# A change to a kernel

A Trainium2 kernel in raw Bass for eight cores. Each change is traced through the code before it is run; then its result is given, and at the end why.

## The inputs

From the reference program:

~~~python
kernel_name = 'mk_seq_preln_d1_jaxref_1024_004a15'
def setup_inputs(seed: int = 0):
    np.random.seed(seed)
    _w = jnp.asarray
    def _L0_attn_setup():
        import jax, jax.numpy as jnp
        import numpy as np
        key = jax.random.key(seed)
        ks = jax.random.split(key, 6)
        B, S, E, N, D = (2, 2048, 1024, 16, 64)
        x = jax.random.normal(ks[0], (B, S, E), dtype=jnp.float32)
        proj_weight = jax.random.normal(ks[1], (E, N, D), dtype=jnp.float32) / jnp.sqrt(float(E))
        attn_weight = jax.random.normal(ks[2], (N, D, D), dtype=jnp.float32) * 0.02
        value_weight = jax.random.normal(ks[3], (N, D, D), dtype=jnp.float32) * 0.02
        lim = 1.0 / np.sqrt(E)
        out_w = jax.random.uniform(ks[4], (E, E), dtype=jnp.float32, minval=-lim, maxval=lim)
        out_b = jax.random.uniform(ks[5], (E,), dtype=jnp.float32, minval=-lim, maxval=lim)
        return {'x': x, 'proj_weight': proj_weight, 'attn_weight': attn_weight, 'value_weight': value_weight, 'out_w': out_w, 'out_b': out_b}
    _L0_attn_in = _L0_attn_setup()
    def _L0_ffn_setup():
        import jax, jax.numpy as jnp
        import numpy as np
        HIDDEN = 1024
        INNER = 4096
        def _weight_quant(w):
            scale = 1.0 / jnp.clip(jnp.mean(jnp.abs(w)), 1e-05)
            wq = jnp.clip(jnp.round(w * scale), -1.0, 1.0) / scale
            return w + jax.lax.stop_gradient(wq - w)
        def _act_quant(x):
            scale = 127.0 / jnp.clip(jnp.max(jnp.abs(x), axis=-1, keepdims=True), 1e-05)
            xq = jnp.clip(jnp.round(x * scale), -128.0, 127.0) / scale
            return x + jax.lax.stop_gradient(xq - x)
        def _bitlinear(x, w):
            return jnp.einsum('bsi,oi->bso', _act_quant(x), _weight_quant(w))
        key = jax.random.key(seed)
        k0, k1, k2, k3 = jax.random.split(key, 4)
        x = jax.random.normal(k0, (4, 2048, HIDDEN), dtype=jnp.float32)
        w_gate = jax.random.normal(k1, (INNER, HIDDEN), dtype=jnp.float32) / np.sqrt(HIDDEN)
        w_up = jax.random.normal(k2, (INNER, HIDDEN), dtype=jnp.float32) / np.sqrt(HIDDEN)
        w_down = jax.random.normal(k3, (HIDDEN, INNER), dtype=jnp.float32) / np.sqrt(INNER)
        return {'x': x, 'w_gate': w_gate, 'w_up': w_up, 'w_down': w_down}
    _L0_ffn_in = _L0_ffn_setup()
    _d = {
        "L0_attn_x": _L0_attn_in["x"],
        "L0_attn_proj_weight": _L0_attn_in["proj_weight"],
        "L0_attn_attn_weight": _L0_attn_in["attn_weight"],
        "L0_attn_value_weight": _L0_attn_in["value_weight"],
        "L0_attn_out_w": _L0_attn_in["out_w"],
        "L0_attn_out_b": _L0_attn_in["out_b"],
        "L0_ffn_w_gate": _L0_ffn_in["w_gate"],
        "L0_ffn_w_up": _L0_ffn_in["w_up"],
        "L0_ffn_w_down": _L0_ffn_in["w_down"],
    }
    _x0 = _d["L0_attn_x"]
    _d["L0_attn_x"] = jax.random.normal(jax.random.fold_in(jax.random.key(seed), 1), (4, 4096, 1024), dtype=_x0.dtype)
    del _x0
    return _d
~~~

## The kernel

This version passes the check below.

~~~python
import numpy as np
import concourse.bass as bass
import concourse.mybir as mybir
from concourse.bass_utils import run_bass_kernel_spmd
from contextlib import ExitStack
F32 = mybir.dt.float32
BF16 = mybir.dt.bfloat16
F8 = mybir.dt.float8e4
ALU = mybir.AluOpType
AFT = mybir.ActivationFunctionType
AX = mybir.AxisListType
M23 = 1.5 * 2.0**23
S, E = 4096, 1024
SEQ = 2048
INNER = 4096
NP = 8
NB = 8
NT = 32
NRC = 32
NBK = 32
NIT = NBK * NRC
NBT = NIT // 2
NTT = SEQ // 128
NIB = INNER // 512
NCH = 24
FIRST = ([("q", 0, k) for k in range(4)] +
         [("ws",), ("v", 0, 0), ("mht",), ("v", 0, 1), ("mhb",), ("v", 0, 2),
          ("mt", 0), ("mb", 0)])
JOB_AFTER = {t: ("v", 0, 3 + t) for t in range(5)}
for _p in range(1, NP):
    _jobs = ([("q", _p, k) for k in range(4)] + [("mt", _p), ("mb", _p)] +
             [("v", _p, k) for k in range(8)])
    for _k, _j in enumerate(_jobs):
        JOB_AFTER[64 * (_p - 1) + 6 + 4 * _k] = _j
JOB_NO = {j: i for i, j in enumerate(FIRST + [JOB_AFTER[t] for t in sorted(JOB_AFTER)])}
def stored_before(s):
    return sum(1 for u in range(s) if u % 8 >= 2 and u % 4 == s % 4)
def tile_after(s):
    if s < 0 or s % 2:
        return None
    r = 4 * (s // 8 + 1) + (s % 8) // 2
    return r if r < NT else None
TR_NO = {("x", 0): 0}
for _i in range(NTT + 1):
    if _i + 1 < NTT:
        TR_NO["x", _i + 1] = len(TR_NO)
    if _i >= 1:
        for _c in range(4):
            TR_NO["g", _i - 1, _c] = len(TR_NO)
def build_program():
    nc = bass.Bass("TRN2", target_bir_lowering=False)
    x_full = nc.dram_tensor("x_full", [S, E], F32, kind="ExternalInput").ap()
    pw_h = nc.dram_tensor("pw", [E, E], F32, kind="ExternalInput").ap()
    awp_h = nc.dram_tensor("awp", [8 * 128, 64], F32, kind="ExternalInput").ap()
    vwp_h = nc.dram_tensor("vwp", [8 * 128, 64], F32, kind="ExternalInput").ap()
    owT_h = nc.dram_tensor("owT", [E, E], F32, kind="ExternalInput").ap()
    ob_h = nc.dram_tensor("ob", [1, E], F32, kind="ExternalInput").ap()
    wgT_h = nc.dram_tensor("wgT", [E, INNER], F32, kind="ExternalInput").ap()
    wuT_h = nc.dram_tensor("wuT", [E, INNER], F32, kind="ExternalInput").ap()
    wdT_h = nc.dram_tensor("wdT", [INNER, E], F32, kind="ExternalInput").ap()
    id32_h = nc.dram_tensor("id32", [128, 128], F32, kind="ExternalInput").ap()
    idbf_h = nc.dram_tensor("idbf", [128, 128], BF16, kind="ExternalInput").ap()
    msk_h = nc.dram_tensor("msk", [8, 16], F32, kind="ExternalInput").ap()
    y_h = nc.dram_tensor("y", [SEQ, E], F32, kind="ExternalOutput").ap()
    h_d = nc.dram_tensor("h_d", [NP, 128, 2, S], BF16, kind="Internal").ap()
    at_d = nc.dram_tensor("at_d", [NTT, 128, NP, 2, 128], BF16, kind="Internal").ap()
    rc_d = nc.dram_tensor("rc_d", [NBK, 2, 512], F32, kind="Internal").ap()
    wgq_h = nc.dram_tensor("wgq", [128, NIB, 8, 512], F8, kind="Internal").ap()
    wuq_h = nc.dram_tensor("wuq", [128, NIB, 8, 512], F8, kind="Internal").ap()
    wdq_h = nc.dram_tensor("wdq", [128, 32, E], F8, kind="Internal").ap()
    def w_chunk(c):
        if c < 8:
            return wgT_h[c * 128:(c + 1) * 128, :]
        if c < 16:
            return wuT_h[(c - 8) * 128:(c - 7) * 128, :]
        if c < 24:
            return wdT_h[(c - 16) * 512:(c - 15) * 512, :].rearrange("(t q) n -> q t n", q=128)
        return owT_h[(c - 24) * 512:(c - 23) * 512, :].rearrange("(t q) n -> q t n", q=128)
    es = ExitStack()
    sem = lambda n: es.enter_context(nc.semaphore(n))
    def alloc(st, n, s, d):
        return st.enter_context(nc.sbuf_tensor(n, s, d))
    def psum(st, n, d=F32, w=512):
        return st.enter_context(nc.psum_tensor(n, [128, w], d))
    id32 = alloc(es, "id32s", [128, 128], F32)
    idb = alloc(es, "idb", [128, 128], BF16)
    ones32 = alloc(es, "ones32", [128, 128], F32)
    onesb = alloc(es, "onesb", [128, 32], BF16)
    msk = alloc(es, "msks", [8, 16], F32)
    eps_t = alloc(es, "eps_t", [128, 1], F32)
    asum = alloc(es, "asum", [128, 48], F32)
    asum3 = alloc(es, "asum3", [128, 3], F32)
    wbar = alloc(es, "wbar", [128, 3], F32)
    sw = alloc(es, "sw", [128, 3], F32)
    m23 = alloc(es, "m23", [128, 2], F32)
    mhp = alloc(es, "mhp", [128, NP, NB], F32)
    mh = alloc(es, "mh", [128, NP], F32)
    mhB = alloc(es, "mhB", [128, 16], F32)
    mx = alloc(es, "mx", [8, 2], F32)
    mrhs = alloc(es, "mrhs", [8, 16], F32)
    mq = alloc(es, "mq", [128, 4], F32)
    bn = alloc(es, "bn", [128, 2, 12], F32)
    mv = alloc(es, "mv", [128, 2, 2], F32)
    sd = alloc(es, "sd", [128, 2], F32)
    rs = alloc(es, "rs", [128, 2], F32)
    cb = alloc(es, "cb", [128, 2, 8], F32)
    t16 = alloc(es, "t16", [128, 16], F32)
    rcp = alloc(es, "rcp", [128, 8], F32)
    at = ExitStack()
    raw = alloc(at, "raw", [128, 2, 4096], F32)
    hb = alloc(at, "hb", [128, 2, 2, S], BF16)
    bd = alloc(at, "bd", [128, 4, NP, 128], BF16)
    hst = alloc(at, "hst", [128, 4, 2, 512], BF16)
    with ExitStack() as p1:
        xa = alloc(p1, "xa", [128, 4, E], F32)
        lnt = alloc(p1, "lnt", [128, 2, E], F32)
        lhi = alloc(p1, "lhi", [128, 2, E], BF16)
        llo = alloc(p1, "llo", [128, 2, E], BF16)
        lnT_hi = alloc(p1, "lnT_hi", [128, 2, 8, 512], BF16)
        lnT_lo = alloc(p1, "lnT_lo", [128, 2, 8, 512], BF16)
        pw_hi = alloc(p1, "pw_hi", [128, 8, E], BF16)
        pw_lo = alloc(p1, "pw_lo", [128, 8, E], BF16)
        bdf = alloc(p1, "bdf", [128, 2, NP, 128], F32)
        pth = [psum(p1, f"pth{i}", BF16, 1024) for i in range(2)]
        ptl = [psum(p1, f"ptl{i}", BF16, 1024) for i in range(2)]
        ph = [psum(p1, f"ph{i}") for i in range(4)]
    with ExitStack() as p2:
        vv = [alloc(p2, "vv0", [128, 2, NRC, 128], BF16)]
        qq = [alloc(p2, "qq0", [128, 2, SEQ], BF16)]
        ow_hi = alloc(p2, "ow_hi", [128, NP, E], BF16)
        ow_lo = alloc(p2, "ow_lo", [128, NP, E], BF16)
        vv.append(alloc(p2, "vv1", [128, 2, NRC, 128], BF16))
        qq.append(alloc(p2, "qq1", [128, 2, SEQ], BF16))
        w32 = alloc(p2, "w32", [128, 4, 1024], F32)
        wlo = alloc(p2, "wlo", [128, 4, 1024], BF16)
        qb = alloc(p2, "qb", [128, 2, 4096], F8)
        sums = alloc(p2, "sums", [128, 512], F32)
        rbc = alloc(p2, "rbc", [128, 512], F32)
        at32 = alloc(p2, "at32", [128, 512], F32)
        ahl = alloc(p2, "ahl", [128, 4, 2, 128], BF16)
        ps = [psum(p2, f"ps{i}") for i in range(4)]
        psm = psum(p2, "psm")
        av1 = psum(p2, "av1")
        av0 = psum(p2, "av0")
        pm = psum(p2, "pm")
    av = [av0, av1]
    at.close()
    ff = ExitStack()
    f_wg = alloc(ff, "f_wg", [128, NIB, 8, 512], F8)
    f_wu = alloc(ff, "f_wu", [128, NIB, 8, 512], F8)
    f_gq = alloc(ff, "f_gq", [128, INNER], BF16)
    f_gT = alloc(ff, "f_gT", [128, INNER], BF16)
    atl = alloc(ff, "atl", [128, 2, NP, 2, 128], BF16)
    xr = alloc(ff, "xr", [128, 2, E], F32)
    obb = alloc(ff, "obb", [128, E], F32)
    f_xT = alloc(ff, "f_xT", [128, 2, E], BF16)
    alloc(ff, "ow_kept", [128, 2, NP, E], BF16)
    xr2 = alloc(ff, "xr2", [128, 2, E], F32)
    f_d = alloc(ff, "f_d", [128, E], F32)
    f_xq = alloc(ff, "f_xq", [128, E], BF16)
    f_sg = alloc(ff, "f_sg", [128, 2, 512], F32)
    f_bn = alloc(ff, "f_bn", [128, 12], F32)
    f_mv = alloc(ff, "f_mv", [128, 2], F32)
    f_c = alloc(ff, "f_c", [128, 8], F32)
    f_sc = alloc(ff, "f_sc", [128, 2, 4], F32)
    f_mx = alloc(ff, "f_mx", [128, 16], F32)
    f_fo = alloc(ff, "f_fo", [128, 2], F32)
    f_gu = alloc(ff, "f_gu", [128, INNER], F32)
    f_wd = alloc(ff, "f_wd", [128, 32, E], F8)
    pf_g = [psum(ff, f"pf_g{i}") for i in range(2)]
    pf_u = [psum(ff, f"pf_u{i}") for i in range(2)]
    pf_t = [psum(ff, f"pf_t{i}", BF16, 1024) for i in range(2)]
    pf_d = [psum(ff, f"pf_d{i}") for i in range(2)]
    ff.close()
    def x_row(i):
        return (xr if i % 4 < 2 else xr2)[:, i % 2, :]
    d_c = sem("d_c"); v_c = sem("v_c"); d_bd = sem("d_bd"); g_bd0 = sem("g_bd0")
    g_bd = sem("g_bd")
    d_xa = [sem(f"d_xa{i}") for i in range(4)]
    d_pw = [sem(f"d_pw{i}") for i in range(8)]
    a_pw = sem("a_pw"); g_pw = sem("g_pw")
    v_var = sem("v_var"); a_std = sem("a_std"); v_ln = sem("v_ln"); a_hi = sem("a_hi")
    v_lo = sem("v_lo"); t_tr = sem("t_tr"); a_ht = sem("a_ht"); v_lt = sem("v_lt")
    t_h = sem("t_h"); a_hh = sem("a_hh"); v_hl = sem("v_hl")
    d_hs = [sem(f"d_hs{i}") for i in range(4)]
    d_raw = [sem("d_raw0"), sem("d_raw1")]; a_wa = sem("a_wa")
    v_as = sem("v_as"); v_mh = sem("v_mh"); t_ms = sem("t_ms"); v_ms = sem("v_ms")
    d_hb = [sem("d_hb0"), sem("d_hb1")]
    t_s = sem("t_s"); a_e = sem("a_e"); v_wl = sem("v_wl"); t_av = sem("t_av")
    v_sm = sem("v_sm"); d_t = sem("d_t"); v_rc = sem("v_rc")
    d_rs = sem("d_rs"); d_rb = sem("d_rb"); v_at = sem("v_at")
    g_ah = sem("g_ah"); d_ah = sem("d_ah")
    a_tq = sem("a_tq"); g_ow = sem("g_ow"); o_wq = [sem("o_wq0"), sem("o_wq1")]
    d_ob = sem("d_ob"); d_x = [sem(f"d_x{i}") for i in range(4)]; g_xb = sem("g_xb")
    d_atl = [sem("d_atl0"), sem("d_atl1")]
    f_op = sem("f_op"); f_x1 = sem("f_x1")
    d_wg = [sem(f"d_wg{i}") for i in range(NIB)]
    d_wu = [sem(f"d_wu{i}") for i in range(NIB)]
    d_wd = [sem(f"d_wd{i}") for i in range(4)]
    f_var = sem("f_var"); f_std = sem("f_std"); f_xqd = sem("f_xqd")
    f_tr = sem("f_tr"); f_te = sem("f_te")
    f_g = sem("f_g"); f_si = sem("f_si"); f_u = sem("f_u"); f_gud = sem("f_gud")
    f_gqd = sem("f_gqd"); f_dn = sem("f_dn"); f_y = sem("f_y")
    d_y = [sem(f"d_y{i}") for i in range(4)]
    job_bank = {("v", 0, 0): psm, ("v", 0, 1): av1, ("v", 0, 2): av0}
    for k in range(4):
        job_bank["q", 0, k] = ps[k]
    pm_before, last = {}, None
    for j in JOB_NO:
        if j not in job_bank:
            pm_before[j] = last
            last = j
    def h_part(s, l):
        if s % 8 < 2:
            return hb[:, s % 8, l, (s // 8) * 512:(s // 8 + 1) * 512]
        return hst[:, s % 4, l, :]
    blk = es.enter_context(nc.Block())
    @blk.sync
    def _(sy):
        def load_x(r):
            if r >= 4:
                sy.wait_ge(v_ln, r - 3)
            sy.dma_start(out=xa[:, r % 4, :],
                         in_=x_full[r * 128:(r + 1) * 128, :]).then_inc(d_xa[r % 4], 16)
        sy.dma_start(out=idb[:], in_=idbf_h).then_inc(d_c, 16)
        for r in range(4):
            load_x(r)
        for o in (0, 512):
            for k in range(8):
                sy.dma_start(out=raw[:, k // 4, (k % 4) * E + o:(k % 4) * E + o + 512],
                             in_=pw_h[k * 128:(k + 1) * 128, o:o + 512]).then_inc(d_pw[k], 16)
        sy.dma_start(out=id32[:], in_=id32_h).then_inc(d_c, 16)
        sy.dma_start(out=msk[:], in_=msk_h).then_inc(d_c, 16)
        sy.wait_ge(g_bd0, 1)
        for k, src in ((0, awp_h), (1, vwp_h)):
            sv = src.rearrange("(p t d) e -> t d p e", p=NP, t=2)
            for t in range(2):
                sy.dma_start(out=bdf[64 * t:64 * t + 64, k, :, 64 * t:64 * t + 64],
                             in_=sv[t]).then_inc(d_bd, 16)
        for s in range(-1, 64):
            if tile_after(s + 1) is not None:
                r = tile_after(s + 1)
                if r == 4:
                    load_x(4)
                    load_x(5)
                if r + 2 < NT:
                    load_x(r + 2)
            if s >= 8 and s % 2 == 0 and (s - 8) // 2 < NCH:
                c = (s - 8) // 2
                if c < 2:
                    sy.wait_ge(a_pw, 16)
                    sy.wait_ge(g_pw, 16)
                else:
                    sy.wait_ge(a_wa, 2 * c - 2)
                sy.dma_start(out=raw[:, c % 2, :], in_=w_chunk(c)).then_inc(d_raw[c % 2], 16)
        def load_hb(p):
            sy.dma_start(out=hb[:, p % 2], in_=h_d[p]).then_inc(d_hb[p % 2], 16)
        def load_raw(c):
            if c < 2:
                sy.wait_ge(a_wa, 48)
            elif c < NCH + 2:
                sy.wait_ge(a_tq, c - 1)
            sy.dma_start(out=raw[:, c % 2, :], in_=w_chunk(c)).then_inc(d_raw[c % 2], 16)
        load_raw(0)
        load_raw(1)
        for n in range(NBK):
            if n == 28:
                sy.wait_ge(g_ow, 2)
                sy.wait_ge(o_wq[0], 16 * NCH // 2)
                sy.wait_ge(o_wq[1], 16 * NCH // 2)
                for ib in range(NIB):
                    sy.dma_start(out=f_wg[:, ib], in_=wgq_h[:, ib]).then_inc(d_wg[ib], 16)
            if n == 29:
                sy.wait_ge(t_s, 2 * 128 * 7)
                sy.wait_ge(t_av, 64 * 7)
                for ib in range(4):
                    sy.dma_start(out=f_wu[:, ib], in_=wuq_h[:, ib]).then_inc(d_wu[ib], 16)
                sy.dma_start(out=obb[:], in_=ob_h.partition_broadcast(128)).then_inc(d_ob, 16)
            if n == 30:
                sy.wait_ge(d_ah, 16 * 29)
                for i in range(2):
                    sy.dma_start(out=x_row(i),
                                 in_=x_full[i * 128:(i + 1) * 128, :]).then_inc(d_x[i], 16)
                    sy.dma_start(out=atl[:, i], in_=at_d[i]).then_inc(d_atl[i], 16)
            sy.wait_ge(v_sm, n + 1)
            for g in range(4):
                sy.dma_start(out=t16[:, 4 * g:4 * g + 4],
                             in_=sums[32 * g:32 * g + 1, :]).then_inc(d_t, 16)
            if n % 4 == 3 and (n + 1) // 4 + 1 < NP:
                p = (n + 1) // 4
                sy.wait_ge(t_s, 2 * 128 * p)
                for k in range(4):
                    sy.wait_ge(d_hs[k], 16 * stored_before(64 + k))
                load_hb(p + 1)
            if n == NBK - 1:
                sy.wait_ge(t_s, 2 * NIT)
                for ib in range(4, NIB):
                    sy.dma_start(out=f_wu[:, ib], in_=wuq_h[:, ib]).then_inc(d_wu[ib], 16)
                sy.wait_ge(t_av, NBT)
                for i in range(2, 4):
                    sy.dma_start(out=x_row(i),
                                 in_=x_full[i * 128:(i + 1) * 128, :]).then_inc(d_x[i], 16)
            sy.wait_ge(v_rc, n + 1)
            if n:
                sy.wait_ge(v_at, n)
            sy.dma_start(out=rc_d[n].rearrange("h (q c) -> q h c", c=4),
                         in_=rcp[:].rearrange("q (h c) -> q h c", h=2)
                         ).then_inc(d_rs, 16)
            sy.wait_ge(d_rs, 16 * (n + 1))
            for hx in range(2):
                sy.dma_start(out=rbc[64 * hx:64 * hx + 64, :],
                             in_=rc_d[n, hx:hx + 1, :].partition_broadcast(64)
                             ).then_inc(d_rb, 16)
            if n + 2 < NCH + 2:
                load_raw(n + 2)
        sy.wait_ge(g_ah, NBK)
        sy.wait_ge(d_ah, 16 * NBK)
        for k in range(4):
            sy.dma_start(out=f_wd[:, 8 * k:8 * (k + 1)],
                         in_=wdq_h[:, 8 * k:8 * (k + 1)]).then_inc(d_wd[k], 16)
        for i in range(2, NTT):
            if i >= 4:
                sy.wait_ge(d_y[i % 4], 16 * (i // 4))
                sy.dma_start(out=x_row(i),
                             in_=x_full[i * 128:(i + 1) * 128, :]).then_inc(d_x[i % 4], 16)
            sy.wait_ge(f_op, 2 * (i - 1))
            sy.dma_start(out=atl[:, i % 2], in_=at_d[i]).then_inc(d_atl[i % 2], 16)
    @blk.gpsimd
    def _(gp):
        gp.memset(bdf[:], 0.0)
        gp.drain().then_inc(g_bd0, 1)
        for u in range(16):
            k, o = u % 8, (u // 8) * 512
            gp.wait_ge(a_pw, u + 1)
            gp.tensor_tensor(pw_lo[:, k, o:o + 512],
                             raw[:, k // 4, (k % 4) * E + o:(k % 4) * E + o + 512],
                             pw_hi[:, k, o:o + 512], ALU.subtract).then_inc(g_pw, 1)
        gp.wait_ge(d_bd, 64)
        for k in range(2):
            gp.tensor_copy(bd[:, 2 * k], bdf[:, k])
        gp.drain()
        for k in range(2):
            gp.tensor_tensor(bd[:, 2 * k + 1], bdf[:, k], bd[:, 2 * k], ALU.subtract)
        gp.drain().then_inc(g_bd, 1)
        for s in range(64):
            b, p = s // 8, s % 8
            if p < 2:
                continue
            gp.wait_ge(v_hl, s + 1)
            gp.dma_start(out=h_d[p, :, :, b * 512:(b + 1) * 512],
                         in_=hst[:, s % 4]).then_inc(d_hs[s % 4], 16)
        def store_ternary(c):
            m, k = c // 8, c % 2
            gp.wait_ge(a_tq, c + 1)
            if c < 16:
                dst = (wgq_h, wuq_h)[m][:, :, c % 8, :]
                gp.dma_start(out=dst, in_=qb[:, k, :].rearrange("q (b n) -> q b n", n=512)
                             ).then_inc(o_wq[k], 16)
            else:
                t0 = 4 * (c - 16)
                gp.dma_start(out=wdq_h[:, t0:t0 + 4, :],
                             in_=qb[:, k, :].rearrange("q (b n) -> q b n", n=E)
                             ).then_inc(o_wq[k], 16)
        def split_ow(c):
            k, t0 = c % 2, 4 * (c - NCH)
            gp.wait_ge(d_raw[k], 16 * (NCH // 2 + c // 2 + 1))
            buf = raw[:, k, :].rearrange("q (t n) -> q t n", n=E)
            for t in range(4):
                for e in (0, 512):
                    gp.tensor_copy(ow_hi[:, t0 + t, e:e + 512], buf[:, t, e:e + 512])
                    gp.drain()
                    gp.tensor_tensor(ow_lo[:, t0 + t, e:e + 512], buf[:, t, e:e + 512],
                                     ow_hi[:, t0 + t, e:e + 512], ALU.subtract)
            gp.drain().then_inc(g_ow, 1)
        def x_bias(i):
            gp.wait_ge(d_x[i % 4], 16 * (i // 4 + 1))
            gp.tensor_tensor(x_row(i), x_row(i), obb[:], ALU.add).then_inc(g_xb, 1)
        for n in range(NBK):
            p, sc = n // 4, n % 4
            if n < NCH:
                store_ternary(n)
            elif n < NCH + 2:
                split_ow(n)
            if n == NBK - 1:
                gp.wait_ge(d_ob, 16)
                x_bias(0)
                x_bias(1)
            gp.wait_ge(v_at, n + 1)
            if n:
                gp.wait_ge(d_ah, 16 * n)
            a32 = at32[:].rearrange("q (t c) -> q t c", c=128)
            gp.tensor_copy(ahl[:, :, 0, :], a32)
            gp.drain()
            gp.tensor_tensor(ahl[:, :, 1, :], a32, ahl[:, :, 0, :], ALU.subtract)
            gp.drain().then_inc(g_ah, 1)
            gp.dma_start(out=at_d[4 * sc:4 * sc + 4, :, p].rearrange("t q l c -> q t (l c)"),
                         in_=ahl[:].rearrange("q t l c -> q t (l c)")
                         ).then_inc(d_ah, 16)
        x_bias(2)
        x_bias(3)
        for i in range(NTT):
            gp.wait_ge(f_y, 2 * (i + 1))
            gp.dma_start(out=y_h[i * 128:(i + 1) * 128, :],
                         in_=x_row(i)).then_inc(d_y[i % 4], 16)
            if i + 4 < NTT:
                x_bias(i + 4)
        for k in range(4):
            gp.wait_ge(d_y[k], 16 * 4)
    @blk.tensor
    def _(te):
        def transpose_tile(r):
            k = r % 2
            te.wait_ge(v_lo, r + 1)
            if r >= 2:
                te.wait_ge(a_ht, r - 1)
                te.wait_ge(v_lt, r - 1)
            for c in range(8):
                te.transpose(pth[k][:, c * 128:(c + 1) * 128],
                             lhi[:, k, c * 128:(c + 1) * 128], idb[:])
            for c in range(8):
                mm = te.transpose(ptl[k][:, c * 128:(c + 1) * 128],
                                  llo[:, k, c * 128:(c + 1) * 128], idb[:])
            mm.then_inc(t_tr, 1)
        def job(kind, p=0, k=0):
            j = (kind, p, k)[:{"q": 3, "v": 3, "mt": 2, "mb": 2}.get(kind, 1)]
            if j not in job_bank:
                if pm_before[j] is not None:
                    te.wait_ge(v_ms, JOB_NO[pm_before[j]] + 1)
            elif kind == "q":
                te.wait_ge(a_ht, NT)
                te.wait_ge(v_lt, NT)
            out = job_bank.get(j, pm)
            h = hb[:, p % 2]
            if kind == "q":
                if p == 0:
                    te.wait_ge(g_bd, 1)
                    te.wait_ge(v_hl, 57)
                elif k == 0 and p >= 2:
                    te.wait_ge(d_hb[p % 2], 16 * (p // 2))
                for i, (al, hl) in enumerate(((0, 0), (0, 1), (1, 0))):
                    mm = te.matmul(out[:], bd[:, al, p, :], h[:, hl, k * 512:(k + 1) * 512],
                                   start=(i == 0), stop=(i == 2))
            elif kind == "v":
                for c in range(4):
                    rc = 4 * k + c
                    for i, (hl, vl) in enumerate(((0, 2), (0, 3), (1, 2))):
                        mm = te.matmul(out[:, c * 128:(c + 1) * 128],
                                       h[:, hl, rc * 128:(rc + 1) * 128], bd[:, vl, p, :],
                                       start=(i == 0), stop=(i == 2))
            elif kind == "mt":
                te.wait_ge(v_ms, JOB_NO["q", p, 3] + 1)
                mm = te.transpose(pm[0:4, 0:128], mq[:], id32[:])
            elif kind == "mb":
                mm = te.matmul(pm[:, 0:8], ones32[0:4, :], mrhs[0:4, 0:8],
                               start=True, stop=True)
            elif kind == "ws":
                te.wait_ge(v_as, 1)
                mm = te.matmul(pm[:, 0:3], ones32[:], asum3[:], start=True, stop=True)
            elif kind == "mht":
                te.wait_ge(v_mh, 1)
                mm = te.transpose(pm[0:8, 0:128], mh[:], id32[:])
            else:
                mm = te.matmul(pm[:, 0:16], ones32[0:8, :], mrhs[:], start=True, stop=True)
            mm.then_inc(t_ms, 1)
        te.wait_ge(d_c, 48)
        for r in range(4):
            transpose_tile(r)
        for s in range(64):
            b, p = s // 8, s % 8
            if p == 0:
                te.wait_ge(a_ht, 4 * b + 4)
                te.wait_ge(v_lt, 4 * b + 4)
            if s >= 4:
                te.wait_ge(v_hl, s - 3)
            for j, (w, l) in enumerate(((pw_hi, lnT_hi), (pw_hi, lnT_lo), (pw_lo, lnT_hi))):
                for c in range(8):
                    if s == 0 and j == 0:
                        te.wait_ge(a_pw, c + 1)
                    if s == 0 and j == 2:
                        te.wait_ge(g_pw, c + 1)
                    if s == 4 and j == 0 and c == 0:
                        te.wait_ge(g_pw, 16)
                    mm = te.matmul(ph[s % 4][:], w[:, c, p * 128:(p + 1) * 128],
                                   l[:, b % 2, c, :], start=(j == 0 and c == 0),
                                   stop=(j == 2 and c == 7))
            mm.then_inc(t_h, 1)
            if tile_after(s) is not None:
                transpose_tile(tile_after(s))
            if 57 <= s < 61:
                job("q", 0, s - 57)
        te.wait_ge(v_hl, 64)
        for j in FIRST[4:]:
            job(*j)
        def scores(it):
            p, sc, rc = it // 128, (it // 32) % 4, it % 32
            if it % 128 == 0:
                te.wait_ge(v_ms, JOB_NO["v", p, 7 if p else 2] + 1)
            if it >= 2:
                te.wait_ge(a_e, 2 * (it - 1))
            h, q = hb[:, p % 2], qq[p % 2]
            for j, (hl, ql) in enumerate(((0, 0), (0, 1), (1, 0))):
                for hx in range(2):
                    mm = te.matmul(ps[2 * (it % 2) + hx][:],
                                   h[64 * hx:64 * hx + 64, hl, rc * 128:(rc + 1) * 128],
                                   q[64 * hx:64 * hx + 64, ql, sc * 512:(sc + 1) * 512],
                                   start=(j == 0), stop=(j == 2), tile_position=(64 * hx, 0))
                    if j == 2:
                        mm.then_inc(t_s, 1)
        w16 = w32.bitcast(BF16)
        def value(it, w, vl, first=False, last=False):
            n, rc, v = it // 32, it % 32, vv[(it // 128) % 2]
            for hx in range(2):
                te.matmul(av[n % 2][64 * hx:64 * hx + 64, :], v[:, vl, rc, 64 * hx:64 * hx + 64],
                          w[hx], start=(first and rc == 0), stop=(last and rc == 31),
                          tile_position=(0, 64 * hx))
        def batch(t):
            n, its = t // 16, (2 * t, 2 * t + 1)
            whi = [[w16[:, it % 4, 1024 * hx + 1:1024 * (hx + 1):2] for hx in range(2)]
                   for it in its]
            wl = [[wlo[:, it % 4, 512 * hx:512 * (hx + 1)] for hx in range(2)] for it in its]
            if t % 16 == 0 and n >= 2:
                te.wait_ge(v_at, n - 1)
            if 6 <= t < 16 and t % 2 == 0:
                te.wait_ge(v_ms, JOB_NO["v", 0, t // 2] + 1)
            for i, it in enumerate(its):
                te.wait_ge(a_e, 2 * it + 2)
                value(it, whi[i], 0, first=True)
                value(it, whi[i], 1)
            for i, it in enumerate(its):
                te.wait_ge(v_wl, it + 1)
                value(it, wl[i], 0, last=True)
            if t % 16 == 0 and n:
                te.wait_ge(v_sm, n)
            for i, it in enumerate(its):
                for g, w in enumerate((whi[i][0], wl[i][0], whi[i][1], wl[i][1])):
                    mm = te.matmul(psm[32 * g:32 * g + 32, :], onesb[:], w,
                                   start=(it % 32 == 0), stop=(it % 32 == 31),
                                   tile_position=(0, 32 * g))
            mm.then_inc(t_av, 1)
        scores(0)
        scores(1)
        for t in range(NBT):
            if t + 1 < NBT:
                scores(2 * t + 2)
                scores(2 * t + 3)
            batch(t)
            if t in JOB_AFTER:
                job(*JOB_AFTER[t])
        def out_proj(i):
            te.wait_ge(d_atl[i % 2], 16 * (i // 2 + 1))
            for eh in range(2):
                if i == 0:
                    te.wait_ge(v_at, NBK - 1)
                    te.wait_ge(v_ms, len(JOB_NO))
                    te.wait_ge(g_ow, 2)
                else:
                    te.wait_ge(f_x1, 2 * (i - 1) + eh + 1)
                    if i >= 3:
                        te.wait_ge(f_y, 2 * (i - 3) + eh + 1)
                for j, (al, o) in enumerate(((0, ow_hi), (0, ow_lo), (1, ow_hi))):
                    for p in range(NP):
                        mm = te.matmul(pf_d[eh][:], atl[:, i % 2, p, al, :],
                                       o[:, p, eh * 512:(eh + 1) * 512],
                                       start=(j == 0 and p == 0), stop=(j == 2 and p == 7))
                mm.then_inc(f_op, 1)
        def x_transpose(i):
            k = TR_NO["x", i]
            te.wait_ge(f_xqd, i + 1)
            if k >= 2:
                te.wait_ge(f_te, k - 1)
            else:
                te.wait_ge(v_sm, NBK)
                te.wait_ge(v_at, NBK)
            for c in range(8):
                mm = te.transpose(pf_t[k % 2][:, c * 128:(c + 1) * 128],
                                  f_xq[:, c * 128:(c + 1) * 128], idb[:])
            mm.then_inc(f_tr, 1)
        out_proj(0)
        for i in range(NTT + 1):
            if i + 1 < NTT:
                out_proj(i + 1)
            if i == 0:
                x_transpose(0)
            if i < NTT:
                te.wait_ge(f_te, TR_NO["x", i] + 1)
                for ib in range(NIB):
                    n = i * NIB + ib
                    if i == 0:
                        te.wait_ge(d_wg[ib], 16)
                    if n >= 2:
                        te.wait_ge(f_si, n - 1)
                    for c in range(8):
                        mm = te.matmul(pf_g[n % 2][:], f_xT[:, i % 2, c * 128:(c + 1) * 128],
                                       f_wg[:, ib, c], start=(c == 0), stop=(c == 7))
                    mm.then_inc(f_g, 1)
                    if i == 0:
                        te.wait_ge(d_wu[ib], 16)
                    if n >= 2:
                        te.wait_ge(f_gud, n - 1)
                    for c in range(8):
                        mm = te.matmul(pf_u[n % 2][:], f_xT[:, i % 2, c * 128:(c + 1) * 128],
                                       f_wu[:, ib, c], start=(c == 0), stop=(c == 7))
                    mm.then_inc(f_u, 1)
            if i + 1 < NTT:
                x_transpose(i + 1)
            if i >= 1:
                j = i - 1
                for c in range(4):
                    k = TR_NO["g", j, c]
                    te.wait_ge(f_gqd, 4 * j + c + 1)
                    te.wait_ge(f_te, k - 1)
                    for ic in range(8):
                        o = c * 1024 + ic * 128
                        mm = te.transpose(pf_t[k % 2][:, ic * 128:(ic + 1) * 128],
                                          f_gq[:, o:o + 128], idb[:])
                    mm.then_inc(f_tr, 1)
                for eh in range(2):
                    te.wait_ge(f_x1, 2 * min(j + 2, NTT - 1) + eh + 1)
                    if j:
                        te.wait_ge(f_y, 2 * (j - 1) + eh + 1)
                    for ic in range(32):
                        if eh == 0 and ic % 8 == 0:
                            te.wait_ge(f_te, TR_NO["g", j, ic // 8] + 1)
                            if j == 0:
                                te.wait_ge(d_wd[ic // 8], 16)
                        mm = te.matmul(pf_d[eh][:], f_gT[:, ic * 128:(ic + 1) * 128],
                                       f_wd[:, ic, eh * 512:(eh + 1) * 512],
                                       start=(ic == 0), stop=(ic == 31))
                    mm.then_inc(f_dn, 1)
    @blk.scalar
    def _(ac):
        def split_pw(u):
            k, o = u % 8, (u // 8) * 512
            ac.wait_ge(d_pw[k], 16 * (u // 8 + 1))
            ac.copy(pw_hi[:, k, o:o + 512],
                    raw[:, k // 4, (k % 4) * E + o:(k % 4) * E + o + 512]).then_inc(a_pw, 1)
        def std_hi(r):
            k = r % 2
            ac.wait_ge(v_var, r + 1)
            ac.activation(sd[:, k:k + 1], mv[:, k, 1:2], AFT.Sqrt, bias=eps_t[:, 0:1],
                          scale=1.0).then_inc(a_std, 1)
            ac.wait_ge(v_ln, r + 1)
            if r >= 2:
                ac.wait_ge(t_tr, r - 1)
            ac.copy(lhi[:, k, :], lnt[:, k, :]).then_inc(a_hi, 1)
        def tile_hi(r):
            b, t = r // 4, r % 4
            ac.wait_ge(t_tr, r + 1)
            ac.copy(lnT_hi[:, b % 2, :, t * 128:(t + 1) * 128],
                    pth[r % 2][:].rearrange("q (c n) -> q c n", n=128)).then_inc(a_ht, 1)
        ac.wait_ge(v_c, 1)
        for r in range(4):
            std_hi(r)
            if r:
                tile_hi(r - 1)
        tile_hi(3)
        for u in range(16):
            split_pw(u)
        for s in range(-1, 64):
            if tile_after(s + 1) is not None:
                std_hi(tile_after(s + 1))
            if s < 0:
                continue
            ac.wait_ge(t_h, s + 1)
            if s % 8 >= 2 and stored_before(s):
                ac.wait_ge(d_hs[s % 4], 16 * stored_before(s))
            ac.copy(h_part(s, 0), ph[s % 4][:]).then_inc(a_hh, 1)
            if tile_after(s) is not None:
                tile_hi(tile_after(s))
            if 12 <= s < 60:
                u = s - 12
                c, o = u // 2, (u % 2) * 2048
                ac.wait_ge(d_raw[c % 2], 16 * (c // 2 + 1))
                buf = raw[:, c % 2, o:o + 2048]
                ac.activation(buf, buf, AFT.Abs, accum_out=asum[:, u:u + 1]).then_inc(a_wa, 1)
        for it in range(NIT):
            p, sc = it // 128, (it // 32) % 4
            for hx in range(2):
                if it % 128 == 0 and hx == 0:
                    ac.wait_ge(v_ms, JOB_NO["mb", p] + 1)
                ac.wait_ge(t_s, 2 * it + hx + 1)
                if it >= 4:
                    ac.wait_ge(t_av, it // 2 - 1)
                ac.activation(w32[:, it % 4, 512 * hx:512 * (hx + 1)],
                              ps[2 * (it % 2) + hx][:], AFT.Exp,
                              bias=cb[:, p % 2, 2 * sc + hx:2 * sc + hx + 1],
                              scale=1.0 / 64).then_inc(a_e, 1)
            if it % 4 == 3 and it // 32 < NCH:
                c, u = it // 32, (it % 32) // 4
                buf = raw[:, c % 2, (u % 4) * 1024:(u % 4 + 1) * 1024]
                if u == 0:
                    ac.wait_ge(d_raw[c % 2], 16 * (NCH // 2 + c // 2 + 1))
                if u < 4:
                    ac.activation(buf, buf, AFT.Identity, bias=m23[:, 0:1],
                                  scale=sw[:, c // 8:c // 8 + 1])
                    if u == 3:
                        ac.drain()
                else:
                    if u == 4 and c >= 2:
                        ac.wait_ge(o_wq[c % 2], 16 * (c // 2))
                    ac.activation(qb[:, c % 2, (u - 4) * 1024:(u - 3) * 1024], buf, AFT.Sign,
                                  bias=m23[:, 1:2], scale=1.0, saturate=False)
                    if u == 7:
                        ac.drain().then_inc(a_tq, 1)
        def std(i):
            ac.wait_ge(f_var, i + 1)
            ac.activation(f_c[:, 0:1], f_mv[:, 1:2], AFT.Sqrt, bias=eps_t[:, 0:1],
                          scale=1.0).then_inc(f_std, 1)
        def x_evac(i):
            k = TR_NO["x", i]
            ac.wait_ge(f_tr, k + 1)
            if i >= 2:
                ac.wait_ge(f_u, (i - 1) * NIB)
            ac.copy(f_xT[:, i % 2, :], pf_t[k % 2][:]).then_inc(f_te, 1)
        std(0)
        x_evac(0)
        for i in range(NTT + 1):
            if i < NTT:
                for ib in range(NIB):
                    n = i * NIB + ib
                    ac.wait_ge(f_g, n + 1)
                    if n >= 2:
                        ac.wait_ge(f_gud, n - 1)
                    ac.activation(f_sg[:, n % 2, :], pf_g[n % 2][:], AFT.Silu,
                                  scale=f_sc[:, i % 2, 0:1]).then_inc(f_si, 1)
                    if ib == 1 and i + 1 < NTT:
                        std(i + 1)
            if i + 1 < NTT:
                x_evac(i + 1)
            if i >= 1:
                j = i - 1
                for c in range(4):
                    k = TR_NO["g", j, c]
                    ac.wait_ge(f_tr, k + 1)
                    if j:
                        ac.wait_ge(f_dn, 2 * j)
                    ac.copy(f_gT[:, c * 1024:(c + 1) * 1024], pf_t[k % 2][:]).then_inc(f_te, 1)
    @blk.vector
    def _(v):
        v.memset(eps_t[:], 1e-5)
        v.memset(m23[:, 0:1], M23)
        v.memset(m23[:, 1:2], -M23)
        v.memset(onesb[:], 1.0)
        v.memset(ones32[:], 1.0)
        v.drain().then_inc(v_c, 1)
        def norm(r):
            k = r % 2
            v.wait_ge(d_xa[r % 4], 16 * (r // 4 + 1))
            v.bn_stats(bn[:, k, 0:6], xa[:, r % 4, 0:512])
            v.bn_stats(bn[:, k, 6:12], xa[:, r % 4, 512:1024])
            v.drain()
            v.bn_aggr(mv[:, k, :], bn[:, k, :])
            v.drain().then_inc(v_var, 1)
            v.wait_ge(a_std, r + 1)
            v.reciprocal(rs[:, k:k + 1], sd[:, k:k + 1])
            v.drain()
            if r >= 2:
                v.wait_ge(a_hi, r - 1)
            v.tensor_scalar(lnt[:, k, :], xa[:, r % 4, :], mv[:, k, 0:1], rs[:, k:k + 1],
                            ALU.subtract, ALU.mult)
            v.drain().then_inc(v_ln, 1)
        def norm_lo(r):
            k = r % 2
            v.wait_ge(a_hi, r + 1)
            if r >= 2:
                v.wait_ge(t_tr, r - 1)
            v.tensor_tensor(llo[:, k, :], lnt[:, k, :], lhi[:, k, :],
                            ALU.subtract).then_inc(v_lo, 1)
        def tile_lo(r):
            b, t = r // 4, r % 4
            v.wait_ge(t_tr, r + 1)
            v.tensor_copy(lnT_lo[:, b % 2, :, t * 128:(t + 1) * 128],
                          ptl[r % 2][:].rearrange("q (c n) -> q c n", n=128)).then_inc(v_lt, 1)
        def maxima(np_):
            v.reduce_max(mx[0:np_, :], pm[0:np_, 0:128].rearrange("q (t d) -> q t d", t=2),
                         axis=AX.X)
            v.drain()
            mr = mrhs[0:np_, 0:2 * np_].rearrange("q (j t) -> q t j", t=2)
            mk = msk[0:np_, 0:2 * np_].rearrange("q (j t) -> q t j", t=2)
            for t in range(2):
                v.tensor_scalar(mr[:, t, :], mk[:, t, :], mx[0:np_, t:t + 1], None, ALU.mult)
        def job(kind, p=0, k=0):
            j = (kind, p, k)[:{"q": 3, "v": 3, "mt": 2, "mb": 2}.get(kind, 1)]
            v.wait_ge(t_ms, JOB_NO[j] + 1)
            bank = job_bank.get(j, pm)
            if kind == "v":
                src = bank[:].rearrange("q (c n) -> q c n", n=128)
                hi = vv[p % 2][:, 0, 4 * k:4 * k + 4, :]
                v.tensor_copy(hi, src)
                v.drain()
                v.tensor_tensor(vv[p % 2][:, 1, 4 * k:4 * k + 4, :], src, hi, ALU.subtract)
            elif kind == "q":
                hi = qq[p % 2][:, 0, k * 512:(k + 1) * 512]
                v.tensor_copy(hi, bank[:])
                v.reduce_max(mq[:, k:k + 1], bank[:], axis=AX.X, apply_absolute_value=True)
                v.drain()
                v.tensor_tensor(qq[p % 2][:, 1, k * 512:(k + 1) * 512], bank[:], hi,
                                ALU.subtract)
            elif kind == "mt":
                maxima(4)
            elif kind == "mb":
                src = pm[:, 0:8].rearrange("q (j t) -> q t j", t=2)
                to = cb[:, p % 2, :].rearrange("q (j t) -> q t j", t=2)
                for t in range(2):
                    v.tensor_scalar(to[:, t, :], src[:, t, :],
                                    mhB[:, 2 * p + t:2 * p + t + 1], None, ALU.mult)
            elif kind == "ws":
                v.tensor_scalar(wbar[:], pm[:, 0:3], 1.0 / (E * INNER), 1e-5,
                                ALU.mult, ALU.max)
                v.drain()
                v.reciprocal(sw[:], wbar[:])
            elif kind == "mht":
                maxima(8)
            else:
                v.tensor_scalar(mhB[:], pm[:, 0:16], -1.01, None, ALU.mult)
            v.drain().then_inc(v_ms, 1)
        for r in range(4):
            norm(r)
            norm_lo(r)
            if r:
                tile_lo(r - 1)
        tile_lo(3)
        for s in range(-1, 64):
            r = tile_after(s + 1)
            if r is not None:
                norm(r)
            if s >= 0:
                b, p = s // 8, s % 8
                v.wait_ge(a_hh, s + 1)
                v.reduce_max(mhp[:, p, b:b + 1], h_part(s, 0), axis=AX.X,
                             apply_absolute_value=True)
                v.tensor_tensor(h_part(s, 1), ph[s % 4][:], h_part(s, 0),
                                ALU.subtract).then_inc(v_hl, 1)
            if r is not None:
                norm_lo(r)
            if tile_after(s) is not None:
                tile_lo(tile_after(s))
            if 58 <= s < 62:
                job("q", 0, s - 58)
        v.wait_ge(a_wa, 48)
        v.reduce_sum(asum3[:], asum[:].rearrange("q (m c) -> q m c", m=3), axis=AX.X)
        v.drain().then_inc(v_as, 1)
        v.reduce_max(mh[:], mhp[:], axis=AX.X)
        v.drain().then_inc(v_mh, 1)
        for j in FIRST[4:]:
            job(*j)
        w16 = w32.bitcast(BF16)
        def low(it):
            k = it % 4
            v.wait_ge(a_e, 2 * it + 2)
            if it >= 4:
                v.wait_ge(t_av, it // 2 - 1)
            v.tensor_tensor(wlo[:, k, :], w32[:, k, :], w16[:, k, 1::2],
                            ALU.subtract).then_inc(v_wl, 1)
        def sums_out(n):
            v.wait_ge(t_av, 16 * n + 16)
            v.tensor_copy(sums[:], psm[:]).then_inc(v_sm, 1)
        def recips(n):
            v.wait_ge(d_t, 64 * (n + 1))
            tv = t16[:].rearrange("q (h l c) -> q h l c", h=2, l=2)
            rv = rcp[:].rearrange("q (h c) -> q h c", h=2)
            v.tensor_tensor(rv, tv[:, :, 0, :], tv[:, :, 1, :], ALU.add)
            v.drain()
            v.reciprocal(rcp[:], rcp[:])
            v.drain().then_inc(v_rc, 1)
        def normed(n):
            v.wait_ge(d_rb, 32 * (n + 1))
            if n:
                v.wait_ge(g_ah, n)
            v.tensor_tensor(at32[:], av[n % 2][:], rbc[:],
                            ALU.mult).then_inc(v_at, 1)
        for t in range(NBT):
            n, bt = t // 16, t % 16
            low(2 * t)
            low(2 * t + 1)
            if n and bt == 0:
                sums_out(n - 1)
            if n and bt == 3:
                recips(n - 1)
            if n and bt == 7:
                normed(n - 1)
            if t - 1 in JOB_AFTER:
                job(*JOB_AFTER[t - 1])
        def x_one(i):
            v.wait_ge(g_xb, i + 1)
            for eh in range(2):
                v.wait_ge(f_op, 2 * i + eh + 1)
                xd = x_row(i)[:, eh * 512:(eh + 1) * 512]
                v.tensor_tensor(xd, xd, pf_d[eh][:], ALU.add).then_inc(f_x1, 1)
            v.drain()
        def stats(i):
            if i:
                v.wait_ge(f_std, i)
            xt = x_row(i)
            v.bn_stats(f_bn[:, 0:6], xt[:, 0:512])
            v.bn_stats(f_bn[:, 6:12], xt[:, 512:1024])
            v.drain()
            v.bn_aggr(f_mv[:], f_bn[:])
            v.drain().then_inc(f_var, 1)
            v.tensor_scalar(f_d[:], xt, f_mv[:, 0:1], None, ALU.subtract)
            v.drain()
            v.reduce_max(f_c[:, 1:2], f_d[:], axis=AX.X, apply_absolute_value=True)
        def quant_rows(i):
            k = i % 2
            v.wait_ge(f_std, i + 1)
            v.reciprocal(f_c[:, 2:3], f_c[:, 0:1])
            v.drain()
            v.tensor_scalar(f_c[:, 3:4], f_c[:, 1:2], f_c[:, 2:3], 1e-5, ALU.mult, ALU.max)
            v.drain()
            v.tensor_scalar(f_sc[:, k, 0:1], f_c[:, 3:4], wbar[:, 0:1], 1.0 / 127,
                            ALU.mult, ALU.mult)
            v.tensor_scalar(f_sc[:, k, 1:2], f_c[:, 3:4], wbar[:, 1:2], 1.0 / 127,
                            ALU.mult, ALU.mult)
            v.reciprocal(f_c[:, 4:5], f_c[:, 3:4])
            v.drain()
            v.tensor_scalar(f_c[:, 5:6], f_c[:, 4:5], f_c[:, 2:3], 127.0, ALU.mult, ALU.mult)
            v.drain()
            v.tensor_scalar(f_d[:], f_d[:], f_c[:, 5:6], M23, ALU.mult, ALU.add)
            v.drain()
            if i:
                v.wait_ge(f_tr, TR_NO["x", i - 1] + 1)
            v.tensor_scalar(f_xq[:], f_d[:], -M23, None, ALU.add).then_inc(f_xqd, 1)
        def result(j):
            for eh in range(2):
                v.wait_ge(f_dn, 2 * j + eh + 1)
                xd = x_row(j)[:, eh * 512:(eh + 1) * 512]
                v.scalar_tensor_tensor(xd, pf_d[eh][:], f_fo[:, j % 2:j % 2 + 1], xd,
                                       ALU.mult, ALU.add).then_inc(f_y, 1)
        sums_out(NBK - 1)
        recips(NBK - 1)
        x_one(0)
        stats(0)
        normed(NBK - 1)
        quant_rows(0)
        for i in range(NTT):
            if i >= 2:
                result(i - 2)
            if i + 1 < NTT:
                x_one(i + 1)
            for ib in range(NIB):
                n = i * NIB + ib
                gu = f_gu[:, ib * 512:(ib + 1) * 512]
                v.wait_ge(f_u, n + 1)
                v.wait_ge(f_si, n + 1)
                v.tensor_tensor(gu, f_sg[:, n % 2, :], pf_u[n % 2][:],
                                ALU.mult).then_inc(f_gud, 1)
                v.drain()
                v.reduce_max(f_mx[:, ib:ib + 1], gu, axis=AX.X, apply_absolute_value=True)
                if ib == 0 and i + 1 < NTT:
                    stats(i + 1)
                if ib == 2 and i + 1 < NTT:
                    quant_rows(i + 1)
            v.drain()
            k = i % 2
            v.reduce_max(f_mx[:, 8:9], f_mx[:, 0:8], axis=AX.X)
            v.drain()
            v.tensor_scalar(f_mx[:, 9:10], f_mx[:, 8:9], f_sc[:, k, 1:2], 1e-5,
                            ALU.mult, ALU.max)
            v.drain()
            v.reciprocal(f_mx[:, 10:11], f_mx[:, 9:10])
            v.tensor_scalar(f_fo[:, k:k + 1], f_mx[:, 9:10], wbar[:, 2:3], 1.0 / 127,
                            ALU.mult, ALU.mult)
            v.drain()
            v.tensor_scalar(f_mx[:, 11:12], f_mx[:, 10:11], f_sc[:, k, 1:2], 127.0,
                            ALU.mult, ALU.mult)
            v.drain()
            for c in range(4):
                gc = f_gu[:, c * 1024:(c + 1) * 1024]
                v.tensor_scalar(gc, gc, f_mx[:, 11:12], M23, ALU.mult, ALU.add)
                v.drain()
                if i:
                    v.wait_ge(f_tr, TR_NO["g", i - 1, c] + 1)
                v.tensor_scalar(f_gq[:, c * 1024:(c + 1) * 1024], gc, -M23, None,
                                ALU.add).then_inc(f_gqd, 1)
        result(NTT - 2)
        result(NTT - 1)
    es.close()
    return nc
def kernel(L0_attn_x, L0_attn_proj_weight, L0_attn_attn_weight,
           L0_attn_value_weight, L0_attn_out_w, L0_attn_out_b,
           L0_ffn_w_gate, L0_ffn_w_up, L0_ffn_w_down):
    import ml_dtypes
    x = np.asarray(L0_attn_x, np.float32)
    pw = np.ascontiguousarray(np.asarray(L0_attn_proj_weight, np.float32)
                              .reshape(E, E))
    aw = np.ascontiguousarray(np.asarray(L0_attn_attn_weight, np.float32)
                              .reshape(8 * 128, 64))
    vw = np.ascontiguousarray(np.asarray(L0_attn_value_weight, np.float32)
                              .reshape(8 * 128, 64))
    owT = np.ascontiguousarray(np.asarray(L0_attn_out_w, np.float32).T)
    ob = np.ascontiguousarray(np.asarray(L0_attn_out_b, np.float32)
                              .reshape(1, E))
    wgT = np.ascontiguousarray(np.asarray(L0_ffn_w_gate, np.float32).T)
    wuT = np.ascontiguousarray(np.asarray(L0_ffn_w_up, np.float32).T)
    wdT = np.ascontiguousarray(np.asarray(L0_ffn_w_down, np.float32).T)
    id32 = np.eye(128, dtype=np.float32)
    idbf = np.eye(128, dtype=ml_dtypes.bfloat16)
    msk = np.ascontiguousarray(np.repeat(np.eye(8, dtype=np.float32), 2, axis=1))
    nc = build_program()
    in_maps = []
    for c in range(8):
        b, sh = c // 2, c % 2
        xr = np.ascontiguousarray(np.roll(x[b], -2048 * sh, axis=0))
        in_maps.append(dict(x_full=xr, pw=pw, awp=aw, vwp=vw, owT=owT, ob=ob,
                            wgT=wgT, wuT=wuT, wdT=wdT, id32=id32, idbf=idbf, msk=msk))
    res = run_bass_kernel_spmd(nc, in_maps, core_ids=list(range(8)))
    y = np.empty((4, S, E), np.float32)
    for c in range(8):
        b, sh = c // 2, c % 2
        y[b, 2048 * sh:2048 * (sh + 1), :] = res.results[c]["y"]
    return y
~~~

## The check

Each version is built for the chip and then run in the instruction-level simulator with its race detector on. The run must end, and the outputs must be finite and agree with the reference within bounds. A version can fail by a data race, a semaphore race, a deadlock, NaN or inf, wrong values, a read of memory that it has not written, or a refusal by the build. The simulator fills memory that was never written with NaN and refuses most reads of bytes that still belong to an earlier tile.

## Change 1, to the kernel above

~~~diff
--- before.py
+++ after.py
@@ -174,10 +174,10 @@
     ff.close()
     def x_row(i):
         return (xr if i % 4 < 2 else xr2)[:, i % 2, :]
-    d_c = sem("d_c"); v_c = sem("v_c"); d_bd = sem("d_bd"); g_bd0 = sem("g_bd0")
+    d_id = sem("d_id"); d_c = sem("d_c"); v_c = sem("v_c"); d_bd = sem("d_bd"); g_bd0 = sem("g_bd0")
     g_bd = sem("g_bd")
     d_xa = [sem(f"d_xa{i}") for i in range(4)]
-    d_pw = [sem(f"d_pw{i}") for i in range(8)]
+    d_pw = [sem(f"d_pw{i}") for i in range(16)]
     a_pw = sem("a_pw"); g_pw = sem("g_pw")
     v_var = sem("v_var"); a_std = sem("a_std"); v_ln = sem("v_ln"); a_hi = sem("a_hi")
     v_lo = sem("v_lo"); t_tr = sem("t_tr"); a_ht = sem("a_ht"); v_lt = sem("v_lt")
@@ -222,13 +222,13 @@
                 sy.wait_ge(v_ln, r - 3)
             sy.dma_start(out=xa[:, r % 4, :],
                          in_=x_full[r * 128:(r + 1) * 128, :]).then_inc(d_xa[r % 4], 16)
-        sy.dma_start(out=idb[:], in_=idbf_h).then_inc(d_c, 16)
+        sy.dma_start(out=idb[:], in_=idbf_h).then_inc(d_id, 16)
         for r in range(4):
             load_x(r)
         for o in (0, 512):
             for k in range(8):
                 sy.dma_start(out=raw[:, k // 4, (k % 4) * E + o:(k % 4) * E + o + 512],
-                             in_=pw_h[k * 128:(k + 1) * 128, o:o + 512]).then_inc(d_pw[k], 16)
+                             in_=pw_h[k * 128:(k + 1) * 128, o:o + 512]).then_inc(d_pw[k + o // 64], 16)
         sy.dma_start(out=id32[:], in_=id32_h).then_inc(d_c, 16)
         sy.dma_start(out=msk[:], in_=msk_h).then_inc(d_c, 16)
         sy.wait_ge(g_bd0, 1)
@@ -462,7 +462,7 @@
             else:
                 mm = te.matmul(pm[:, 0:16], ones32[0:8, :], mrhs[:], start=True, stop=True)
             mm.then_inc(t_ms, 1)
-        te.wait_ge(d_c, 48)
+        te.wait_ge(d_id, 16)
         for r in range(4):
             transpose_tile(r)
         for s in range(64):
@@ -489,6 +489,7 @@
             if 57 <= s < 61:
                 job("q", 0, s - 57)
         te.wait_ge(v_hl, 64)
+        te.wait_ge(d_c, 32)
         for j in FIRST[4:]:
             job(*j)
         def scores(it):
@@ -631,7 +632,7 @@
     def _(ac):
         def split_pw(u):
             k, o = u % 8, (u // 8) * 512
-            ac.wait_ge(d_pw[k], 16 * (u // 8 + 1))
+            ac.wait_ge(d_pw[u], 16)
             ac.copy(pw_hi[:, k, o:o + 512],
                     raw[:, k // 4, (k % 4) * E + o:(k % 4) * E + o + 512]).then_inc(a_pw, 1)
         def std_hi(r):
~~~

### Trace

1. The hunks in order.
 - Semaphore list: `d_id` is added. `d_pw` grows from 8 to 16 entries. `d_c` stays.
 - Sync: the `idb` load now increments `d_id`, not `d_c`.
 - Sync: the `pw` loads into `raw` increment `d_pw[k + o // 64]`, not `d_pw[k]`.
 - Tensor, start: `te.wait_ge(d_c, 48)` becomes `te.wait_ge(d_id, 16)`.
 - Tensor, after the 64 `ph` groups: `te.wait_ge(d_c, 32)` is added before `for j in FIRST[4:]`.
 - Scalar, `split_pw`: the wait becomes `ac.wait_ge(d_pw[u], 16)`.
 - No buffer, bank, shape or compute operand changes.

2. Semaphore space. The old list counts as follows: 19 through `g_pw`, 37 through `a_wa`, 59 through `o_wq`, 69 through `f_x1`, 89 through `d_wd`, 105 through `d_y`. The change adds 1 + 8, giving 114. The Trainium skill's overview gives 256 hardware semaphores per core, of which some are reserved; there is still room. The names `d_id` and `d_pw8` to `d_pw15` collide with none in the list.

3. `idb`. The writer is `sy.dma_start(out=idb[:], in_=idbf_h).then_inc(d_id, 16)`, the first instruction of the sync stream, with no wait before it. Its only readers are on the tensor engine: `transpose_tile`, `x_transpose`, and the `f_gq` transposes. All follow `te.wait_ge(d_id, 16)` in program order. Only one DMA increments `d_id`, so 16 cannot be reached by a mixture. The DMA page says only the full 16 means that all the data landed, and 16 is what is waited for. This read is covered.

4. `d_pw` indexing. The loop is `for o in (0, 512): for k in range(8)`.
 - o=0, k=0: index 0 + 0 = 0. o=0, k=7: index 7.
 - o=512: 512 // 64 = 8, so k=0 gives 8, k=3 gives 11, k=7 gives 15.
 - Reader: `k, o = u % 8, (u // 8) * 512`. u=0 gives (0,0); u=11 gives (3,512); u=15 gives (7,512). Thus index = k + 8·(o/512) = u in every case.
 Each semaphore gets exactly one increment of 16, and `ac.wait_ge(d_pw[u], 16)` asks for exactly that DMA. The slices agree too: both sides use `raw[:, k // 4, (k % 4) * E + o : ... + 512]`; for u=11 that is slot 0, columns 3584 to 4095. The wait is now bound to its own half even if two halves are in flight together.

5. Does any other place still use `d_pw` with the old counts? The gpsimd `pw_lo` loop waits on `a_pw, u + 1`, and sync's reload of `raw` waits on `a_pw, 16` and `g_pw, 16`. Neither names `d_pw`. The chain for `raw` is DMA u, then the ACT copy u, then `a_pw` = u+1, then the gpsimd subtract, and the reload at s=8 (c=0) follows both 16s. The tensor waits at s=0 (`a_pw, c + 1`, `g_pw, c + 1`) cover the first halves, enough for p=0 to 3, whose columns end at 512. At s=4, `g_pw, 16` covers the second halves, and since gpsimd had itself waited for each `a_pw`, `pw_hi` is covered as well.

6. `d_c` now gets two increments, from `id32` and `msk`, for a total of 32. Are any other waits on `d_c` printed? Only the tensor engine's. `wait_ge(d_c, 32)` demands both full counts, so a mixed 16 cannot pass it.

7. Question: is `id32` read before the new wait? Readers are `te.transpose(pm[0:4, 0:128], mq[:], id32[:])` in "mt" and `te.transpose(pm[0:8, 0:128], mh[:], id32[:])` in "mht". Jobs issued inside the s loop are `job("q", 0, s - 57)` for s = 57 to 60, that is k = 0 to 3. Their branch uses `bd` and `hb` only. FIRST[4:] begins at ("ws",) and contains "mht" and ("mt",0). All other "mt" jobs come from `JOB_AFTER`, with the earliest at t=6+16=22 for p=1, after the wait. Every `id32` read therefore follows the wait on the same queue.

8. Question: is `msk` ordered for the vector engine, which has no `d_c` wait at all? It is read only in `maxima`, called for "mht" and "mt". Each call follows `v.wait_ge(t_ms, JOB_NO[j] + 1)`. JOB_NO of "mht" is 6, so the wait is for 7. The tensor engine reaches increment 5 and up only after `te.wait_ge(d_c, 32)`, and `mm.then_inc(t_ms, 1)` is attached to the engine instruction. DMA → tensor wait → `t_ms` → vector: the order is complete. The vector q jobs at s = 58 to 61 do not touch `msk`.

9. Question: did the old 48 wait order anything else by chance? With it gone, transposes may start while `pw` loads still run.
 - The first transposes read `lhi` and `llo` behind `te.wait_ge(v_lo, r + 1)`; the vector engine had waited `a_hi, r + 1` before `llo`, so both are written.
 - They write `pth`/`ptl`, four banks apart from `ph0` to `ph3`. For r=2, 3 the waits `a_ht, r - 1` and `v_lt, r - 1` protect reuse.
 - `ones32` is written by vector memsets with `v.drain()`, and read in "ws" after `v_as`, itself a later vector signal. It never depended on `d_c`.
 - `bd` is read in the q jobs after `g_bd, 1`, and `bdf`'s loads have their own `d_bd, 64`.
 Nothing is left uncovered by the earlier start.

10. Deadlock. `d_id` needs only the first sync instruction. `id32` and `msk` are issued before `sy.wait_ge(g_bd0, 1)`; ahead of them stand four `load_x` calls with r < 4, which have no wait, and the 16 `pw` loads, also without one. So `d_c` reaches 32 independently of the tensor engine. The added wait sits after `v_hl, 64`, and nothing that satisfies it depends on later tensor work. On ACT, `d_pw[u]` follows sixteen unconditional DMAs. No cycle arises.

11. Weighing. No fault turned up. The riskiest moved access is the vector engine's `msk` read in `maxima`, which now rests on the later tensor wait. It is closed by `te.wait_ge(d_c, 32)` before `for j in FIRST[4:]`, together with `v.wait_ge(t_ms, JOB_NO[j] + 1)`. The values computed are the same as before. The forecast is that this version will pass.

Verdict before the run: it passes the check (chance of passing: 96 in 100).

### Result

The version passed the check. It also gave the right result on a Trainium2 chip.

## Why change 1 passed

A near version failed with a semaphore race:

~~~text
SemaphoreRace: Activation (I-29190) waits for semaphore $110 d_pw0 >= 16, which can be met by SP (I-51) (incremented it to 16) and also by SP (I-59) (incremented it to 32): on hardware the wait may pass after either.
~~~

From that version to this one:

~~~diff
--- before.py
+++ after.py
@@ -178,5 +178,5 @@
     g_bd = sem("g_bd")
     d_xa = [sem(f"d_xa{i}") for i in range(4)]
-    d_pw = [sem(f"d_pw{i}") for i in range(8)]
+    d_pw = [sem(f"d_pw{i}") for i in range(16)]
     a_pw = sem("a_pw"); g_pw = sem("g_pw")
     v_var = sem("v_var"); a_std = sem("a_std"); v_ln = sem("v_ln"); a_hi = sem("a_hi")
@@ -229,5 +229,5 @@
             for k in range(8):
                 sy.dma_start(out=raw[:, k // 4, (k % 4) * E + o:(k % 4) * E + o + 512],
-                             in_=pw_h[k * 128:(k + 1) * 128, o:o + 512]).then_inc(d_pw[k], 16)
+                             in_=pw_h[k * 128:(k + 1) * 128, o:o + 512]).then_inc(d_pw[k + o // 64], 16)
         sy.dma_start(out=id32[:], in_=id32_h).then_inc(d_c, 16)
         sy.dma_start(out=msk[:], in_=msk_h).then_inc(d_c, 16)
@@ -633,5 +633,5 @@
         def split_pw(u):
             k, o = u % 8, (u // 8) * 512
-            ac.wait_ge(d_pw[k], 16 * (u // 8 + 1))
+            ac.wait_ge(d_pw[u], 16)
             ac.copy(pw_hi[:, k, o:o + 512],
                     raw[:, k // 4, (k % 4) * E + o:(k % 4) * E + o + 512]).then_inc(a_pw, 1)
~~~

The riskiest place is the `pw` load. Each row block k arrives by two DMAs, for o = 0 and o = 512, both issued with no wait between. The near version gave both `d_pw[k]` and had ACT wait for 16 before it copied the first half, and for 32 before the second. Its message names SP I-51 and I-59, eight loads apart: the two halves for k = 0. Either can bring `d_pw0` to 16. The DMA page says two DMAs in flight that share a semaphore can fill each other's count before the earlier data has landed.

Here `.then_inc(d_pw[k + o // 64], 16)` and `ac.wait_ge(d_pw[u], 16)` give each half its own semaphore, so one DMA alone can meet each wait.

The same shared lines stand in the passing kernel. Likely `te.wait_ge(d_c, 48)` protected them: ACT runs `tile_hi(3)`, which waits on `t_tr`, before `split_pw`. The 48 includes `id32`, issued after all the `pw` loads. By the DMA page, a 128-partition load uses all 16 engines, and each engine's increment follows its earlier writes. The narrower wait on `d_id` drops that cover. Step 8's `msk` order, through `te.wait_ge(d_c, 32)` and `t_ms`, also holds.

The trace in hindsight. The forecast was right. Step 4 decided it: index k + 8·(o/512) equals u for u=0, 11 and 15, and each of the 16 semaphores has one increment of 16. Step 9 asked what the old 48 had ordered by chance and saw that `pw` loads may still run, but it did not say that the 48 had also ordered them before ACT's waits on `d_pw`; step 4 covers them for this version. Step 11 ranked `msk` as riskiest, while the near version's message shows the sharper risk was `d_pw`. The pass agrees with steps 3, 7, 8 and 10 on `idb`, `id32`, `msk` and the absence of a deadlock. No step rested on left-out lines.

To carry over. When a wait at the start of an engine's stream is narrowed, check which other DMAs its count had ordered. Where two DMAs in flight share a semaphore, a wait takes an intermediate count, and the increment it does not count is ordered neither after the wait nor after the counted one, give each its own semaphore and match producer and consumer indices.
